# A change to a kernel

A Trainium2 kernel in raw Bass. Each change is traced through the code before it is run; then its result is given, and at the end why.

## The inputs

From the reference program:

~~~python
kernel_name = 'mk_perceiver_d2_seqx_r8_da69f1'
~~~

The reference program's inputs, by name, type and shape:

~~~text
x: float32 [2, 128, 128]
ctx_1024: float32 [2, 2048, 128]
mask_Bx1xSxS2_ff0: float32 [2, 1, 128, 2048]
L0_xattn_wq: float32 [128, 16, 8]
L0_xattn_wk: float32 [128, 16, 8]
L0_xattn_wv: float32 [128, 16, 8]
L0_xattn_wo: float32 [16, 8, 128]
L0_attn_W_dq: float32 [64, 128]
L0_attn_W_uq: float32 [128, 64]
L0_attn_W_dkv: float32 [64, 128]
L0_attn_W_uk: float32 [128, 64]
L0_attn_W_uv: float32 [128, 64]
L0_attn_W_o: float32 [128, 128]
L0_ffn_W: float32 [8, 128, 128]
L0_ffn_b: float32 [8, 128]
L0_ffn_logits: float32 [8]
L0_ffn_u: float32 [8]
L1_xattn_Wq: float32 [128, 128]
L1_xattn_Wk: float32 [128, 128]
L1_xattn_Wv: float32 [128, 128]
L1_xattn_Wo: float32 [128, 128]
L1_xattn_bo: float32 [128]
L1_attn_attn_w: float32 [384, 128]
L1_attn_attn_b: float32 [384]
L1_attn_out_w: float32 [128, 128]
L1_attn_out_b: float32 [128]
L1_ffn_router_weight: float32 [16, 128]
L1_ffn_e_bias: float32 [16]
L1_ffn_gate_w: float32 [16, 64, 128]
L1_ffn_up_w: float32 [16, 64, 128]
L1_ffn_down_w: float32 [16, 128, 64]
L1_ffn_sh_gate_w: float32 [128, 128]
L1_ffn_sh_up_w: float32 [128, 128]
L1_ffn_sh_down_w: float32 [128, 128]
~~~

## The kernel

This version passes the check below. Parts that the changes do not touch are left out, as marked.

~~~python
from contextlib import ExitStack
import numpy as np
import concourse.bass as bass
from concourse import mybir
F32 = mybir.dt.float32
BF16 = mybir.dt.bfloat16
U16 = mybir.dt.uint16
U32 = mybir.dt.uint32
I32 = mybir.dt.int32
ALU = mybir.AluOpType
ACT = mybir.ActivationFunctionType
AX = mybir.AxisListType
P = 128
B = 2
H = 16
HD = P // H
SK = 2048
NP = H // 2
NN = NP * B
KB = SK // P
PARTS = 3
SLOTS = [(0, 0), (0, 1), (0, 2), (1, 0), (1, 1), (2, 0)]
K_TIMES = [sum(kp == part for kp, _ in SLOTS) for part in range(PARTS)]
K_LOADS = 2 * PARTS
K_BASE = [sum(K_TIMES[:part]) * HD for part in range(PARTS)]
HR = len(SLOTS) * HD
HOFF = 64
VW = HD + 1
VP = 32
Q_BANK = (0, 1, 4, 5)
WARM = 36
EARLY_BANK = ((2, 3, 6, 7), (2, 3, 2, 3))
V_BANK = ((2, 3, 6, 7, 4, 5, 7, 4), (7, 6, 7, 6, 4, 5, 7, 4))
V_EARLY = (3, 4)
K_LATE = (1, 4)
U = 4
E = 16
FB = E * 64 // P
FB1 = FB + 1
GROUPS = 4
SCALE = float(HD) ** -0.5
BIG = 3.0e38
BIGHALF = 2.0e38
EPS = 1e-5
ROUTED_SCALE = 2.5
PK_A = dict(x=0, wk0=256, ident=384, wq0=512, wv0=640, wo0=768)
PK_A1_W = 512
PK_A_W = 896
PK_B = dict(wk1=0, wv1=128, wq1=256, wo1=384, w_oT=512, w_uv=640, w_uk=704, aq=768, ak=896, av=1024,
            aoT=1152, router=1280, hsel=1296, qsel=1300, sel_o=1304, bq=1322, bk=1323,
            fill=1324, nfill=1325, upper=1326)
PK_B_W = 1454
PK_C = dict(w_dq=0, w_uqT=128, w_dkv=256)
PK_C_W = 384
PK_R = dict(u=0, logits=8, bo1=16, bv=144, bout=272, ebias=400, ones=416)
PK_R_W = 544
PK_M = dict(gate=0, up=1152, down=2304)
PK_M_W = 3456
K1_BANK = (0, 1, 2, 3)
S_BANK = ((4, 5, 6, 7), (0, 1, 2, 3))
PV_BANK = (4, 0)
BACK_BANK = (5, 1)
SUF_BANK = 6
def perceiver_kernel(nc, packA, packB, packC, packR, packM, ffnW, ffnb, mask, ctxT, selq_d, rep_d, cm_d, out):
    with ExitStack() as ctx:
        def sb(name, shape, dt=F32):
            return ctx.enter_context(nc.sbuf_tensor(name, shape, dt))
        sems = {}
        def S(name):
            if name not in sems:
                sems[name] = ctx.enter_context(nc.semaphore(name))
            return sems[name]
        bank = ctx.enter_context(nc.psum_tensor("bank", [P, 8, 512], F32))
        kscr = nc.dram_tensor("k_scratch", (2, B, PARTS, H, HD, SK), BF16, kind="Internal").ap()
        wA = sb("wA", [P, PK_A_W])
        wB = sb("wB", [P, PK_B_W])
        wC = sb("wC", [64, PK_C_W])
        wR = sb("wR", [1, PK_R_W])
        wM = sb("wM", [P, PK_M_W])
        ctxT_s = sb("ctxT_s", [P, B * SK])
        mask_s = sb("mask_s", [P, B, SK])
        selq = sb("selq", [P, 2 * PARTS * P], BF16)
        rep = sb("rep", [PARTS * E, FB * P], BF16)
        ident_b = sb("ident_b", [P, P], BF16)
        cm = sb("cm", [P, 2, 4, P], BF16)
        kparts = sb("kparts", [P, PARTS, B * SK], BF16)
        k_rest = [sb(f"k_rest{i}", [P, 512]) for i in range(4)]
        v_all = [sb(f"v_all{l}", [P, B, KB, H, VW]) for l in range(2)]
        kpair = [sb(f"kpair{i}", [P, SK], BF16) for i in range(U)]
        q_rows = sb("q_rows", [P, NP, B * P], BF16)
        q_rest = sb("q_rest", [P, B * P])
        q_parts = sb("q_parts", [P, PARTS, B * P], BF16)
        q_exp = [sb(f"q_exp{i}", [P, P], BF16) for i in range(2)]
        mx = [sb(f"mx{i}", [P, 4, 2]) for i in range(2)]
        negm = [sb(f"negm{i}", [P, 2]) for i in range(2)]
        m_rows = [sb(f"m_rows{i}", [P, P], BF16) for i in range(2)]
        probs = sb("probs", [P, 4, 512])
        o_sb = [sb(f"o_sb{i}", [P, P]) for i in range(2)]
        o_rec = sb("o_rec", [P, B, H])
        onorm = sb("onorm", [P, B, P])
        oT = sb("oT", [P, B * P])
        x = wA[:, 0:B * P].rearrange("p (b d) -> p b d", b=B)
        st = sb("st", [P, B, 6])
        mv = sb("mv", [P, B, 2])
        ve = sb("ve", [P, B])
        mhalf = sb("mhalf", [P, B])
        y0 = sb("y0", [P, B])
        yt = sb("yt", [P, B])
        rstd = sb("rstd", [P, B])
        xn = sb("xn", [P, B, P])
        xnT = sb("xnT", [P, B * P])
        dead_v = v_all[0][:, :, :, :, :].rearrange("p b k h w -> p (b k h w)")
        kexp = dead_v[:, 0:B * 4 * P].rearrange("p (b j k) -> p b j k", b=B, j=4)
        qexp = dead_v[:, B * 4 * P + B * H * VP:2 * B * 4 * P + B * H * VP].rearrange("p (b g q) -> p b g q", b=B, g=4)
        v32 = dead_v[:, B * 4 * P:B * 4 * P + B * H * VP].rearrange("p (b h w) -> p b h w", b=B, h=H)
        s_sb = sb("s_sb", [P, 2 * 4, 512])
        wide = mask_s[:, :, :].rearrange("p b (w n) -> p (b w) n", n=512)
        o_flat = wide[:, 4:6, :]
        q_s = sb("q_s", [P, B, P])
        k_s = sb("k_s", [P, B, P])
        bq_s = sb("bq_s", [P, 1])
# ... lines 122 to 148 left out
        r_v8 = sb("r_v8", [P, B, 8])
        r_top = sb("r_top", [P, B, 8])
        r_top4 = sb("r_top4", [P, B, 8])
        r_mr = sb("r_mr", [P, B, 8])
        r_gm = sb("r_gm", [P, B, 8])
        r_msk = sb("r_msk", [P, B, E])
        r_mr2 = sb("r_mr2", [P, B, E])
        r_sum = sb("r_sum", [P, B])
        comb = sb("comb", [P, B, E])
        comb_rest = sb("comb_rest", [P, B, E])
        comb_parts = sb("comb_parts", [P, B, PARTS, E], BF16)
        combT = sb("combT", [PARTS * E, B * P], BF16)
        f_t = s_sb[:, :, :].rearrange("p w n -> p (w n)")[:, 0:FB1 * 256].rearrange("p (f t) -> p f t", t=256)
        f_h = dead_v[:, 0:FB1 * 256].rearrange("p (f t) -> p f t", t=256)
        f_a = kpair[0][:, :].bitcast(F32)[:, 0:512].rearrange("p (i t) -> p i t", i=2)
        f_c = wide[:, 0:4, :].rearrange("p w (i t) -> p (w i) t", t=256)
        def A_(k, w=P):
            return wA[:, PK_A[k]:PK_A[k] + w]
        def B_(k, w=P):
            return wB[:, PK_B[k]:PK_B[k] + w]
        def C_(k):
            return wC[:, PK_C[k]:PK_C[k] + P]
        def R_(k, w=P):
            return wR[0:1, PK_R[k]:PK_R[k] + w]
        ident = A_("ident")
        ones_row = R_("ones")
        sel_o = B_("sel_o", 18)
        WK = [A_("wk0"), B_("wk1")]
        WV = [A_("wv0"), B_("wv1")]
        WQ = [A_("wq0"), B_("wq1")]
        WO = [A_("wo0"), B_("wo1")]
        def heads_ps(b):
            return bank[:, 7 - b, 256:256 + H * 9].rearrange("p (h c) -> p h c", c=9)
        def s_max_of(b):
            v = s_neg[:, b, :].rearrange("p (j r) -> p j r", j=4)[:, :, 0:P]
            return v.rearrange("p j (g r) -> p g j r", r=32)[:, :, :, 0]
        def r_bank(k):
            return 2 if k % 2 else 7
        def k_bank(l, c):
            return K1_BANK[c] if l else 4 + c
        def load_head(eng, l, p, b, u, a):
            for kp in range(PARTS):
                times = K_TIMES[kp]
                row = a * HOFF + K_BASE[kp]
                src = kscr[l, b, kp, p * 2 + a:p * 2 + a + 1, :, :].rearrange("h d t -> (h d) t")
                src = src.unsqueeze(1).to_broadcast([HD, times, SK])
                eng.dma_start(kpair[u][row:row + times * HD, :], src).then_inc(S(f"k_loaded{u}"), 16)
        block = ctx.enter_context(nc.Block())
        @block.sync
        def _(sp):
            sp.dma_start(wA[:, 0:PK_A1_W], packA[:, 0:PK_A1_W]).then_inc(S("in_A"), 16)
            sp.dma_start(ctxT_s[:, 0:1024], ctxT[:, 0:1024]).then_inc(S("in_ctx0"), 16)
            sp.dma_start(wA[:, PK_A1_W:PK_A_W], packA[:, PK_A1_W:PK_A_W]).then_inc(S("in_A2"), 16)
            sp.dma_start(ctxT_s[:, 1024:2048], ctxT[:, 1024:2048]).then_inc(S("in_ctx1"), 16)
            sp.dma_start(selq[:, :].bitcast(U16), selq_d).then_inc(S("in_selq"), 16)
            for c in range(2, 4):
                sp.dma_start(ctxT_s[:, c * 1024:(c + 1) * 1024], ctxT[:, c * 1024:(c + 1) * 1024]) \
                    .then_inc(S(f"in_ctx{c}"), 16)
            for b in range(B):
                sp.dma_start(mask_s[:, b, :], mask[b, 0, :, :]).then_inc(S(f"in_mask{b}"), 16)
            def store_k(l, b, half):
                sp.wait_ge(S("k_low"), 8 * l + 4 * b + 2 * half + 2)
                t = half * SK // 2
                for kp in range(PARTS):
                    sp.dma_start(kscr[l, b, kp, :, :, t:t + SK // 2],
                                 kparts[:, kp, b * SK + t:b * SK + t + SK // 2]).then_inc(S(f"k_stored{b}"), 16)
            def load_k(l, p, b, u):
                for a in range(2):
                    load_head(sp, l, p, b, u, a)
            def cross_k(l, n):
                if n % NP == 0:
                    sp.wait_ge(S(f"k_stored{n // NP}"), 16 * 2 * PARTS * (l + 1))
                if l or n >= U:
                    sp.wait_ge(S("b_done"), 8 * (NN * l + n - U + 1))
                load_k(l, n % NP, n // NP, n % U)
            for half in range(2):
                store_k(0, 0, half)
            sp.wait_ge(S("k_stored0"), 16 * 2 * PARTS)
            sp.wait_ge(S("k_ones"), U)
            load_head(sp, 0, 0, 0, 0, 0)
            for n in range(1, 3):
                cross_k(0, n)
            sp.dma_start(wB[:, :], packB).then_inc(S("in_B"), 16)
            for n in range(3, 6):
                cross_k(0, n)
            for half in range(2):
                store_k(0, 1, half)
                cross_k(0, 6 + half)
            sp.dma_start(biases[:, :, :].rearrange("p k d -> p (k d)"),
                         packR[0:1, PK_R["bo1"]:PK_R["bo1"] + 3 * P].to_broadcast([P, 3 * P])).then_inc(S("in_bias"), 16)
            sp.dma_start(wC[:, :], packC).then_inc(S("in_C"), 16)
            for n in range(8, NN):
                cross_k(0, n)
            sp.dma_start(wM[:, :], packM).then_inc(S("in_M"), 16)
            sp.dma_start(rep[:, :].bitcast(U16), rep_d).then_inc(S("in_M"), 16)
            sp.dma_start(cm[:, :, :, :].rearrange("p t c k -> p (t c k)").bitcast(U16), cm_d).then_inc(S("in_M"), 16)
            sp.wait_ge(S("idx"), 1)
            idx = sp.value_load(gidx[0:1, 0:1], min_val=0, max_val=7)
            sp.dma_start(wsel[:, :], ffnW[bass.ds(idx, 1), :, :]).then_inc(S("in_sel"), 16)
            sp.dma_start(bsel[:, :], ffnb[bass.ds(idx, 1), :].to_broadcast([P, P])).then_inc(S("in_sel"), 16)
            for half in range(2):
                store_k(1, 0, half)
            for n in range(6):
                cross_k(1, n)
            for half in range(2):
                store_k(1, 1, half)
                cross_k(1, 6 + half)
            for n in range(8, NN):
                cross_k(1, n)
            sp.wait_ge(S("y_ready"), 2)
            sp.dma_start(out.rearrange("b t d -> t b d"), x).then_inc(S("out_done"), 16)
            sp.wait_ge(S("out_done"), 16)
        @block.gpsimd
        def _(pool):
            pool.memset(mhalf[:, :], -0.5).then_inc(S("mhalf"), 1)
            two_ones = float(np.array([0x3F80, 0x3F80], np.uint16).view(np.float32)[0])
            for i in range(U):
                pool.memset(kpair[i][:, :].bitcast(F32), two_ones).then_inc(S("k_ones"), 1)
            def norm(ph):
                pool.wait_ge(S(f"{ph}_var"), 1)
                pool.tensor_tensor(y0[:, :], ve[:, :], mhalf[:, :], ALU.pow).then_inc(S(f"{ph}_y0"), 1)
            def prep_k(l, c):
                pool.wait_ge(S("k_mid"), 4 * l + c + 1)
                cols = slice(c * 512, (c + 1) * 512)
                pool.tensor_tensor(kparts[:, 2, cols], k_rest[c][:, :], kparts[:, 1, cols], ALU.subtract) \
                    .then_inc(S("k_low"), 1)
            def split_k(l, i):
                cols = slice((4 + i) * 512, (5 + i) * 512)
                done = 3 * (4 * l + i)
                pool.wait_ge(S("k_staged"), 4 * l + i + 1)
                pool.wait_ge(S("k_low"), 8 * l + 4 + i)
                if l and i == 0:
                    pool.wait_ge(S("k_stored1"), 16 * 2 * PARTS)
                pool.tensor_copy(kparts[:, 0, cols], s_sb[:, i, :]).then_inc(S("k_pool"), 1)
                pool.wait_ge(S("k_pool"), done + 1)
                pool.tensor_tensor(k_rest[i][:, :], s_sb[:, i, :], kparts[:, 0, cols], ALU.subtract) \
                    .then_inc(S("k_pool"), 1)
                pool.wait_ge(S("k_pool"), done + 2)
                pool.tensor_copy(kparts[:, 1, cols], k_rest[i][:, :]).then_inc(S("k_pool"), 1)
                pool.wait_ge(S("k_pool"), done + 3)
                pool.tensor_tensor(kparts[:, 2, cols], k_rest[i][:, :], kparts[:, 1, cols], ALU.subtract) \
                    .then_inc(S("k_low"), 1)
            def cross(l):
                g0 = NN * l
                for i in range(4 - K_LATE[l]):
                    split_k(l, i)
                for n in range(NN):
                    g = g0 + n
                    m3 = m_rows[n % 2][:, :].rearrange("q (a r) -> q a r", a=2)
                    pool.wait_ge(S("neg_done"), g + 1)
                    if g >= 2:
                        pool.wait_ge(S("qe_rows"), g - 1)
                    pool.tensor_copy(m3[:, :, HR], negm[n % 2][:, :]).then_inc(S("m_high"), 1)
                    pool.wait_ge(S("m_high"), g + 1)
                    pool.tensor_tensor(m3[:, :, HR + 1], negm[n % 2][:, :], m3[:, :, HR], ALU.subtract) \
                        .then_inc(S("m_rows"), 1)
                    if n < K_LATE[l]:
                        split_k(l, 4 - K_LATE[l] + n)
            def self_attention(l):
                if l:
                    pool.wait_ge(S("v32"), 2)
                    pool.wait_ge(S("in_bias"), 16)
                    v = v32[:, :, :, 0:HD]
                    bias = biases[:, 1, :].rearrange("p (h d) -> p h d", h=H).unsqueeze(1)
                    pool.tensor_tensor(v, v, bias.to_broadcast([P, B, H, HD]), ALU.add).then_inc(S("v_biased"), 1)
                pool.wait_ge(S("q_s"), l + 1)
                for b in range(B):
                    pool.tensor_tensor(qexp[:, b, :, :], q_s[:, b, :].unsqueeze(1).to_broadcast([P, 4, P]),
                                       B_("hsel", 4).unsqueeze(2).to_broadcast([P, 4, P]), ALU.mult) \
                        .then_inc(S("qexp"), 1)
            pool.wait_ge(S("mhalf"), 1)
# ... lines 320 to 331 left out
            pool.wait_ge(S("v32_zero"), 1)
            pool.memset(v32[:, :, :, HD:HD + 1], 1.0).then_inc(S("v32_ones"), 1)
            norm("n1")
            self_attention(0)
# ... lines 336 to 346 left out
        def _(act):
            act.dma_start(wR[:, :], packR).then_inc(S("in_R"), 16)
            chain = [0]
            def link(ins):
                chain[0] += 1
                ins.then_inc(S("act_link"), 1)
                act.wait_ge(S("act_link"), chain[0])
            def copy(dst, src, scale=1.0):
                return act.activation(dst, src, ACT.Copy, scale=scale)
            def prep_k(l, c):
                act.wait_ge(S("k_proj"), 4 * l + c + 1)
                if l and c == 0:
                    act.wait_ge(S("k_stored0"), 16 * 2 * PARTS)
                copy(kparts[:, 0, c * 512:(c + 1) * 512], bank[:, k_bank(l, c), :]).then_inc(S("k_high"), 1)
            def stage_k(l, i):
                act.wait_ge(S("k_ramp"), 4 * l + i + 1)
                copy(s_sb[:, i, :], bank[:, EARLY_BANK[l][i], :]).then_inc(S("k_staged"), 1)
            def prep_v(l, c):
                act.wait_ge(S("v_proj"), 8 * l + c + 1)
                copy(v_all[l][:, c // 4, c % 4 * 4:c % 4 * 4 + 4, :, 0:HD],
                     bank[:, V_BANK[l][c], :].rearrange("p (k h d) -> p k h d", k=4, h=H)).then_inc(S("v_copied"), 1)
            def norm(ph):
                act.wait_ge(S(f"{ph}_xnTp"), 1)
                copy(xnT[:, :], bank[:, 0, 0:256]).then_inc(S(f"{ph}_xnT"), 1)
            def query(l):
                act.wait_ge(S("q_proj"), l + 1)
                copy(q_parts[:, 0, :], bank[:, 1, 0:256], SCALE).then_inc(S("q_high"), 1)
            def put_rows(l, k):
                act.wait_ge(S("q_placed"), l + 1)
                copy(q_rows[:, 2 * k:2 * k + 2, :], bank[:, Q_BANK[k], :].rearrange("p (i q) -> p i q", i=2)) \
                    .then_inc(S("q_rows"), 1)
            def cross(l):
                g0 = NN * l
                def put_qe(n):
                    act.wait_ge(S("qe_rows"), g0 + n + 1)
                    copy(q_exp[n % 2][:, :], bank[:, 6, 0:P]).then_inc(S("qe_put"), 1)
                def take_o(n):
                    act.wait_ge(S("pv_done"), 4 * (g0 + n + 1))
                    copy(o_sb[n % 2][:, :], bank[:, 7, 0:P]).then_inc(S("o_taken"), 1)
                def exp_unit(n, j):
                    act.wait_ge(S("b_done"), 8 * (g0 + n) + j + 1)
                    if j % 2 == 0 and 4 * (g0 + n) + j // 2 >= 2:
                        act.wait_ge(S("pv_done"), 4 * (g0 + n) + j // 2 - 1)
                    act.activation(probs[:, j % 4, :], bank[:, 4 + j % 2, :], ACT.Exp).then_inc(S("exp_done"), 1)
                k1_after = {(14, 7): 0, (15, 2): 1, (15, 4): 2, (15, 6): 3}
                if l:
                    for k in range(2):
                        put_rows(l, k)
                else:
                    act.wait_ge(S("gum_sum"), 1)
                    act.activation(gum[:, 33:34], gum[:, 32:33], ACT.Ln).then_inc(S("gum_lse"), 1)
                    act.wait_ge(S("gum_lse"), 1)
                    act.activation(gum[:, 62:63], gum[:, 33:34], ACT.Exp, scale=-1.0)
                for c in range(V_EARLY[l], 8):
                    prep_v(l, c)
                put_qe(0)
                for n in range(NN):
                    for j in range(8):
                        exp_unit(n, j)
                        if j == 1 and n:
                            take_o(n - 1)
                        if j == 5 and n + 1 < NN:
                            put_qe(n + 1)
                        if l == 0 and (n, j) in k1_after:
                            prep_k(1, k1_after[n, j])
                take_o(NN - 1)
                act.wait_ge(S("oT_p"), l + 1)
                copy(oT[:, :], bank[:, 0, 0:256]).then_inc(S("oT"), 1)
            def self_attention(l):
# ... lines 416 to 423 left out
                    copy(k_s[:, :, :], wide_k).then_inc(S("k_s"), 1)
                    copy(q_s[:, :, :], wide_q, SCALE).then_inc(S("q_s"), 1)
                act.wait_ge(S("v_self"), l + 1)
                act.wait_ge(S("v32_ones"), 1)
                copy(v32[:, :, :, 0:HD], bank[:, 3, 0:256].rearrange("p (b h d) -> p b h d", b=B, d=HD)) \
                    .then_inc(S("v32"), 1)
                def exp_fill(b):
                    act.wait_ge(S("s_neg"), 2 * l + b + 1)
                    act.activation(e_fill[:, b, :].rearrange("p (g j) -> p g j", g=4),
                                   s_max_of(b), ACT.Exp,
                                   bias=B_("fill", 1)).then_inc(S("e_fill"), 1)
                def exp_group(b, g):
                    act.wait_ge(S("st_done"), 8 * l + 4 * b + g + 1)
                    act.activation(s_sb[:, 4 * b + g, :], bank[:, S_BANK[b][g], :], ACT.Exp).then_inc(S("s_exp"), 1)
                def flat(b):
                    act.wait_ge(S("pv_self"), 8 * l + 4 * b + 4)
                    copy(o_flat[:, b, :], bank[:, PV_BANK[b], :]).then_inc(S("o_flat"), 1)
                act.wait_ge(S("neg_t"), 2 * l + 1)
                copy(s_row[:, 0, :, :].rearrange("p j q -> p (j q)"), bank[:, S_BANK[0][3], :]).then_inc(S("s_row"), 1)
                if l:
                    exp_fill(0)
                for g in range(4):
                    exp_group(0, g)
                if l:
                    exp_fill(1)
                for g in range(4):
                    exp_group(1, g)
                for b in range(B):
                    flat(b)
                if l:
                    act.wait_ge(S("attT_p"), 1)
                    copy(attT[:, :], bank[:, 3, 0:256]).then_inc(S("attT"), 1)
            act.wait_ge(S("in_R"), 16)
            link(act.activation(gum[:, 0:8], R_("u", 8), ACT.Ln))
            act.activation(gum[:, 8:16], gum[:, 0:8], ACT.Ln, scale=-1.0).then_inc(S("gum_ln"), 1)
            act.wait_ge(S("gum_shift"), 1)
            act.activation(gum[:, 24:32], gum[:, 16:24], ACT.Exp).then_inc(S("gum_exp"), 1)
            for c in range(3):
                prep_k(0, c)
            norm("n0")
            prep_k(0, 3)
            query(0)
            for i in range(4):
                stage_k(0, i)
            act.wait_ge(S("in_mask1"), 16)
            act.activation(probs[:, :, :].rearrange("p w n -> p (w n)"), mask_s[:, 1, :], ACT.Abs,
                           accum_out=flag_f[:, 1:2]).then_inc(S("mask1_sum"), 1)
            for k in range(2):
                put_rows(0, k)
            for c in range(V_EARLY[0]):
                prep_v(0, c)
            act.wait_ge(S("k_stored0"), 16 * 2 * PARTS)
            act.wait_ge(S("k_ones"), U)
            load_head(act, 0, 0, 0, 0, 1)
            cross(0)
            for c in range(2):
                prep_v(1, c)
            norm("n1")
            self_attention(0)
            for c in range(2, 4):
                prep_v(1, c)
            for i in range(2):
                stage_k(1, i)
            norm("n2")
            for i in range(2, 4):
                stage_k(1, i)
            norm("n3")
            query(1)
            cross(1)
            norm("n4")
            self_attention(1)
            norm("n5")
            act.wait_ge(S("r_logits"), 1)
            act.activation(r_e[:, :, :], bank[:, 1, 0:2 * E].rearrange("p (b e) -> p b e", b=B),
                           ACT.Exp, scale=-1.0).then_inc(S("r_exp"), 1)
            def tanh(f):
                act.wait_ge(S("f_done"), f + 1)
                act.activation(f_t[:, f, :], bank[:, 3 + f % 4, 0:256], ACT.Tanh, scale=0.5) \
                    .then_inc(S("f_tanh"), 1)
            for f in range(4):
                tanh(f)
            act.wait_ge(S("combT_p"), 1)
            copy(combT[:, :], bank[0:PARTS * E, 2, 0:256]).then_inc(S("combT"), 1)
            for f in range(4, FB1):
                tanh(f)
                if f - 4 < FB // 2:
                    act.wait_ge(S("rep_done"), f - 3)
                    copy(f_c[:, 2 * f - 8:2 * f - 6, :], bank[:, r_bank(f - 4), :].rearrange("p (i t) -> p i t", i=2)) \
                        .then_inc(S("f_weight"), 1)
        @block.vector
        def _(dve):
            chain = [0]
            def link(ins):
                chain[0] += 1
                ins.then_inc(S("dve_link"), 1)
                dve.wait_ge(S("dve_link"), chain[0])
            V = nc.vector
            for i in range(2):
                V.memset(m_rows[i][:, :], 0.0).then_inc(S("m_zero"), 1)
                V.memset(v_all[i][:, :, :, :, HD:VW], 1.0).then_inc(S("v_zero"), 1)
            V.memset(ones_sq[:, :], 1.0)
            V.memset(r_gs[:, :, :], -BIG)
# ... lines 526 to 528 left out
            def fold(step):
                dve.wait_ge(S(f"fold{step}"), 1)
                if step == 1:
                    V.tensor_copy(w_g[:, :], bank[:, 4, 0:P])
                    V.tensor_copy(w_gT[:, :], bank[:, 4, P:2 * P])
                    V.tensor_copy(v_eff[:, :], bank[0:64, 4, 2 * P:3 * P]).then_inc(S("fold1_c"), 1)
                elif step == 2:
                    V.tensor_copy(wv_eff[:, :], bank[:, 5, 0:P])
                    V.tensor_copy(k_effT[:, :], bank[0:64, 5, P:2 * P]).then_inc(S("fold2_c"), 1)
                else:
                    V.tensor_copy(wk_eff[:, :], bank[:, 4, 0:P]).then_inc(S("fold3_c"), 1)
# ... lines 540 to 558 left out
            def prep_k(l, c):
                k = 4 * l + c
                cols = slice(c * 512, (c + 1) * 512)
                dve.wait_ge(S("k_high"), k + 1)
                V.tensor_tensor(k_rest[c][:, :], bank[:, k_bank(l, c), :], kparts[:, 0, cols], ALU.subtract) \
                    .then_inc(S("k_rest1"), 1)
                dve.wait_ge(S("k_rest1"), k + 1)
                V.tensor_copy(kparts[:, 1, cols], k_rest[c][:, :]).then_inc(S("k_mid"), 1)
            def query(l):
                dve.wait_ge(S("q_high"), l + 1)
                link(V.scalar_tensor_tensor(q_rest[:, :], bank[:, 1, 0:256], SCALE, q_parts[:, 0, :],
                                            ALU.mult, ALU.subtract))
                link(V.tensor_copy(q_parts[:, 1, :], q_rest[:, :]))
                V.tensor_tensor(q_parts[:, 2, :], q_rest[:, :], q_parts[:, 1, :], ALU.subtract) \
                    .then_inc(S("q_split"), 1)
            def choose():
                dve.wait_ge(S("gum_lse"), 1)
                link(V.tensor_scalar(gum[:, 36:44], gum[:, 16:24], gum[:, 33:34], None, ALU.subtract))
                dve.wait_ge(S("gum_ln"), 1)
                link(V.tensor_tensor(gum[:, 44:52], gum[:, 36:44], gum[:, 8:16], ALU.subtract))
                link(V.max(gum[:, 52:60], gum[:, 44:52]))
                V.max_index(gidx[:, :], gum[:, 52:60], gum[:, 44:52]).then_inc(S("idx"), 1)
            def put_rows(l, k):
                dve.wait_ge(S("q_placed"), l + 1)
                V.tensor_copy(q_rows[:, 2 * k:2 * k + 2, :],
                              bank[:, Q_BANK[k], :].rearrange("p (i q) -> p i q", i=2)).then_inc(S("q_rows2"), 1)
            def cross(l):
                g0 = NN * l
                def maxima(n, w):
                    dve.wait_ge(S("a_done"), 4 * (g0 + n) + w + 1)
                    V.tensor_reduce(mx[n % 2][:, w, :], bank[:, 2 * (w % 2):2 * (w % 2) + 2, :], AX.X, ALU.max) \
                        .then_inc(S("max_done"), 1)
                def negate(n):
                    dve.wait_ge(S("max_done"), 4 * (g0 + n + 1))
                    if g0 + n >= 2:
                        dve.wait_ge(S("m_rows"), g0 + n - 1)
                    V.tensor_reduce(negm[n % 2][:, :], mx[n % 2][:, :, :].rearrange("p w a -> p a w"), AX.X, ALU.max,
                                    negate=True).then_inc(S("neg_done"), 1)
                def divide():
                    dve.wait_ge(S("o_heads"), g0 + NN)
                    for b in range(B):
                        V.reciprocal(o_rec[:, b, :], heads_ps(b)[:, :, HD]).then_inc(S("o_rec"), 1)
                    for b in range(B):
                        dve.wait_ge(S("o_rec"), B * l + b + 1)
                        V.tensor_tensor(onorm[:, b, :].rearrange("p (h d) -> p h d", h=H), heads_ps(b)[:, :, 0:HD],
                                        o_rec[:, b, :].unsqueeze(2).to_broadcast([P, H, HD]), ALU.mult) \
                            .then_inc(S("o_div"), 1)
                if l:
                    for k in range(2, 4):
                        put_rows(l, k)
                for w in range(4):
                    maxima(0, w)
                negate(0)
                for w in range(2):
                    maxima(1, w)
                for n in range(NN):
                    if n + 1 < NN:
                        maxima(n + 1, 2)
                        maxima(n + 1, 3)
                    elif l == 0:
                        prep_k(1, 1)
                        prep_k(1, 2)
                    if n + 1 < NN:
                        negate(n + 1)
                    if l == 0 and n == 2:
                        choose()
                    if n + 2 < NN:
                        maxima(n + 2, 0)
                        maxima(n + 2, 1)
                    elif l == 0:
                        prep_k(1, 0 if n + 1 < NN else 3)
                divide()
                if l == 0:
                    fold(1)
                for b in range(B):
                    dve.wait_ge(S("o_out"), 2 * l + b + 1)
                    last = V.tensor_tensor(x[:, b, :], bank[:, 1 + b, 0:P], x[:, b, :], ALU.add)
                link(last)
            def self_attention(l, within=None):
                heads4 = B_("hsel", 4).unsqueeze(2).to_broadcast([P, 4, P])
                def expand_k(b):
                    dve.wait_ge(S("k_s"), l + 1)
                    V.tensor_tensor(kexp[:, b, :, :], k_s[:, b, :].unsqueeze(1).to_broadcast([P, 4, P]), heads4,
                                    ALU.mult).then_inc(S("kexp"), 1)
                def s_max(b):
                    dve.wait_ge(S("sa_done"), 2 * l + b + 1)
                    neg = s_max_of(b)
                    if l == 0 and b == 0:
                        dve.wait_ge(S("neg_zero"), 1)
                    for i in range(2):
# ... lines 649 to 655 left out
                def finish(b):
                    if l:
                        dve.wait_ge(S("suf"), 1)
                        dve.wait_ge(S("e_fill"), b + 1)
                        w = H * VW
                        suf = bank[:, SUF_BANK, b * w:(b + 1) * w].rearrange("p (h c) -> p h c", c=VW)
                        link(V.tensor_tensor(o_fill[:, b, :, :], suf,
                                             e_fill[:, b, :].unsqueeze(2).to_broadcast([P, H, VW]), ALU.mult))
                    dve.wait_ge(S("o_back"), 2 * l + b + 1)
                    o = bank[:, BACK_BANK[b], :].rearrange("p (h w) -> p h w", w=VP)
                    if l:
                        link(V.tensor_tensor(o_fill[:, b, :, :], o_fill[:, b, :, :], o[:, :, 0:VW], ALU.add))
                        o = o_fill[:, b, :, :]
                    link(V.reciprocal(s_rec[:, b, :], o[:, :, HD]))
                    V.tensor_tensor(att[:, b, :].rearrange("p (h d) -> p h d", h=H), o[:, :, 0:HD],
                                    s_rec[:, b, :].unsqueeze(2).to_broadcast([P, H, HD]), ALU.mult) \
                        .then_inc(S("att"), 1)
                for b in range(B):
                    expand_k(b)
                for b in range(B):
                    s_max(b)
                dve.wait_ge(S("neg_t"), 2 * l + 2)
                V.tensor_copy(s_row[:, 1, :, :].rearrange("p j q -> p (j q)"), bank[:, S_BANK[1][3], :]).then_inc(S("s_row"), 1)
                if within:
                    within()
                for b in range(B):
                    finish(b)
                dve.wait_ge(S("att"), 2 * l + 2)
                if l == 0:
                    link(V.tensor_tensor(x[:, :, :], att[:, :, :], x[:, :, :], ALU.add))
                else:
                    dve.wait_ge(S("att_out"), 1)
                    link(V.tensor_tensor(x[:, :, :], bank[:, 4, 0:256].rearrange("p (b d) -> p b d", b=B), x[:, :, :],
                                         ALU.add))
            dve.wait_ge(S("in_R"), 16)
            link(V.tensor_reduce(gum[:, 34:35], R_("logits", 8), AX.X, ALU.max))
            V.tensor_scalar(gum[:, 16:24], R_("logits", 8), gum[:, 34:35], None, ALU.subtract) \
                .then_inc(S("gum_shift"), 1)
            def gum_sum():
                dve.wait_ge(S("gum_exp"), 1)
                V.tensor_reduce(gum[:, 32:33], gum[:, 24:32], AX.X, ALU.add).then_inc(S("gum_sum"), 1)
            dve.wait_ge(S("in_A"), 16)
            norm("n0", gum_sum)
            for c in range(4):
                prep_k(0, c)
            query(0)
            dve.wait_ge(S("in_mask0"), 16)
            V.tensor_scalar(s_sb[:, 4:8, :].rearrange("p w n -> p (w n)"), mask_s[:, 0, :], 0.0, None, ALU.not_equal,
                            ALU.add, accum_out=flag_f[:, 0:1])
            for k in range(2, 4):
                put_rows(0, k)
            dve.wait_ge(S("mask1_sum"), 1)
            V.tensor_scalar(flag_f[:, 2:3], flag_f[:, 1:2], 0.0, None, ALU.not_equal).then_inc(S("flag_rows"), 1)
            dve.wait_ge(S("flag_sum"), 1)
            V.tensor_copy(flag_i[:, :], bank[0:1, 7, 0:1]).then_inc(S("flag"), 1)
            cross(0)
            def add_bias(bias, ready):
                ready()
                link(V.tensor_tensor(x[:, :, :], x[:, :, :], bias.unsqueeze(1).to_broadcast([P, B, P]), ALU.add))
            def n1_before():
                fold(2)
            def n1_after():
                fold(3)
            norm("n1", n1_before, n1_after)
            self_attention(0)
            norm("n2")
            dve.wait_ge(S("n2_xn"), B)
            add_bias(bsel[:, :], lambda: dve.wait_ge(S("in_sel"), 32))
            dve.wait_ge(S("ff_out"), 1)
            link(V.tensor_tensor(x[:, :, :], bank[:, 1, 0:256].rearrange("p (b d) -> p b d", b=B), x[:, :, :], ALU.add))
            norm("n3")
            query(1)
            add_bias(biases[:, 0, :], lambda: dve.wait_ge(S("in_bias"), 16))
            cross(1)
            V.tensor_scalar(bq_s[:, :], B_("bq", 1), SCALE, None, ALU.mult).then_inc(S("bq_s"), 1)
            norm("n4")
            self_attention(1, lambda: add_bias(biases[:, 2, :], lambda: None))
            norm("n5")
            dve.wait_ge(S("r_exp"), 1)
            link(V.tensor_scalar(r_e[:, :, :], r_e[:, :, :], 1.0, None, ALU.add))
            link(V.reciprocal(r_sc[:, :, :], r_e[:, :, :]))
            link(V.tensor_tensor(r_scb[:, :, :], r_sc[:, :, :],
                                 bank[:, 1, 64:64 + E].unsqueeze(1).to_broadcast([P, B, E]), ALU.add))
            g4 = r_scb[:, :, :].rearrange("p b (g k) -> p (b g) k", k=4)
            V.tensor_tensor(r_six[:, :, 0:3], g4[:, :, 0:3], g4[:, :, 1:4], ALU.add)
            V.tensor_tensor(r_six[:, :, 3:5], g4[:, :, 0:2], g4[:, :, 2:4], ALU.add)
            link(V.tensor_tensor(r_six[:, :, 5:6], g4[:, :, 0:1], g4[:, :, 3:4], ALU.add))
            link(V.tensor_reduce(r_gs[:, :, 0:4], r_six[:, :, :].rearrange("p (b g) s -> p b g s", b=B), AX.X, ALU.max))
            for b in range(B):
                last = V.max(r_v8[:, b, :], r_gs[:, b, :])
            link(last)
            link(V.tensor_copy(r_top[:, :, 0:2], r_v8[:, :, 0:2]))
            for b in range(B):
                last = V.match_replace(r_mr[:, b, :], r_top[:, b, :], r_gs[:, b, :], BIG)
            link(last)
            link(V.tensor_scalar(r_gm[:, :, :], r_mr[:, :, :], BIGHALF, None, ALU.is_ge))
            link(V.tensor_tensor(r_msk[:, :, :].rearrange("p b (g k) -> p b g k", k=4),
                                 r_scb[:, :, :].rearrange("p b (g k) -> p b g k", k=4),
                                 r_gm[:, :, 0:4].unsqueeze(3).to_broadcast([P, B, GROUPS, 4]), ALU.mult))
            link(V.tensor_scalar(r_msk[:, :, :], r_msk[:, :, :], 0.0, None, ALU.add))
            for b in range(B):
                last = V.max(r_v8[:, b, :], r_msk[:, b, :])
            link(last)
# ... lines 759 to 767 left out
            link(V.tensor_scalar(r_sum[:, :], r_sum[:, :], ROUTED_SCALE, None, ALU.mult))
            link(V.tensor_tensor(comb[:, :, :], r_mr2[:, :, :], r_sum[:, :].unsqueeze(2).to_broadcast([P, B, E]),
                                 ALU.mult))
            link(V.tensor_copy(comb_parts[:, :, 0, :], comb[:, :, :]))
# ... lines 772 to 791 left out
        def _(pe):
            T = nc.tensor
            def mm(out_, lhsT, rhs, start=True, stop=True, **kw):
                return T.matmul(out_, lhsT=lhsT, rhs=rhs, start=start, stop=stop, **kw)
            def prep_k(l, c):
                if l == 0:
                    pe.wait_ge(S(f"in_ctx{c // 2}"), 16)
                mm(bank[:, k_bank(l, c), :], WK[l], ctxT_s[:, c * 512:(c + 1) * 512]).then_inc(S("k_proj"), 1)
            def early_k(l, i):
                if l == 0:
                    pe.wait_ge(S(f"in_ctx{2 + i // 2}"), 16)
                    if i >= 2:
                        pe.wait_ge(S("k_rest1"), i + 1)
                elif i >= 2:
                    pe.wait_ge(S("k_staged"), 4 + i - 1)
                mm(bank[:, EARLY_BANK[l][i], :], WK[l], ctxT_s[:, (4 + i) * 512:(5 + i) * 512]).then_inc(S("k_ramp"), 1)
            def v_tile(out_, l, t):
                return mm(out_, ctxT_s[:, t * P:(t + 1) * P], WV[l])
            def prep_v(l, c):
                used = [i for i in range(c) if V_BANK[l][i] == V_BANK[l][c]]
                if used:
                    pe.wait_ge(S("v_copied"), 8 * l + used[-1] + 1)
                for i in range(4):
                    last = v_tile(bank[:, V_BANK[l][c], i * P:(i + 1) * P], l, 4 * c + i)
                last.then_inc(S("v_proj"), 1)
            def transpose_xn(ph):
                for b in range(B):
                    pe.wait_ge(S(f"{ph}_xn"), b + 1)
                    last = T.transpose(bank[:, 0, b * P:(b + 1) * P], xn[:, b, :], ident)
                last.then_inc(S(f"{ph}_xnTp"), 1)
            def norm(ph):
                transpose_xn(ph)
                pe.wait_ge(S(f"{ph}_xnT"), 1)
            def query(l):
                mm(bank[:, 1, 0:256], WQ[l], xnT[:, :]).then_inc(S("q_proj"), 1)
            def place_q():
                for i in range(2):
                    for s in range(PARTS):
                        for g in range(4):
                            r = slice(32 * g, 32 * g + 32)
                            o = (i * PARTS + s) * P
                            last = mm(bank[:, Q_BANK[g], i * 256:(i + 1) * 256], selq[r, o:o + P],
                                      q_parts[r, s, :], start=(s == 0), stop=(s == PARTS - 1))
                last.then_inc(S("q_placed"), 1)
            def cross(l, masked):
                g0 = NN * l
                def put_exp(n):
                    pe.wait_ge(S("m_rows"), g0 + n + 1)
                    if g0 + n:
                        pe.wait_ge(S("qe_put"), g0 + n)
                    mm(bank[:, 6, 0:P], m_rows[n % 2][:, :], ident_b[:, :], stop=False)
                    mm(bank[:, 6, 0:P], ident_b[:, :], q_rows[:, n % NP, (n // NP) * P:(n // NP + 1) * P], start=False) \
                        .then_inc(S("qe_rows"), 1)
                def a_ready(n, w):
                    if w == 0:
                        pe.wait_ge(S(f"k_loaded{n % U}"), K_LOADS * 16 * ((g0 + n) // U + 1))
                    if 4 * (g0 + n) + w >= 2:
                        pe.wait_ge(S("max_done"), 4 * (g0 + n) + w - 1)
                def a_head(n, w, a):
                    rows, keys = slice(a * HOFF, (a + 1) * HOFF), slice(w * 512, (w + 1) * 512)
                    o = bank[:, 2 * (w % 2) + a, :]
                    last = mm(o, q_rows[rows, n % NP, (n // NP) * P:(n // NP + 1) * P], kpair[n % U][rows, keys],
                              stop=not masked)
                    if masked:
                        last = mm(o, ident, mask_s[:, n // NP, keys], start=False)
                    return last
                def b_unit(n, j):
                    k, a = j // 2, j % 2
                    rows = slice(a * HOFF, (a + 1) * HOFF)
                    if j == 0:
                        pe.wait_ge(S("qe_put"), g0 + n + 1)
                    if n == 0 and j < 2:
                        pe.wait_ge(S("v_copied"), 8 * (l + 1))
                    if 8 * (g0 + n) + j >= 2:
                        pe.wait_ge(S("exp_done"), 8 * (g0 + n) + j - 1)
                    for t in range(4):
                        c = 4 * k + t
                        o = bank[:, 4 + j % 2, t * P:(t + 1) * P]
                        last = mm(o, kpair[n % U][rows, c * P:(c + 1) * P], q_exp[n % 2][rows, :], stop=not masked)
                        if masked:
                            last = mm(o, mask_s[:, n // NP, c * P:(c + 1) * P], ident, start=False)
                    last.then_inc(S("b_done"), 1)
                def pv_group(n, k):
                    if k == 0 and g0 + n:
                        pe.wait_ge(S("o_taken"), g0 + n)
                    pe.wait_ge(S("exp_done"), 8 * (g0 + n) + 2 * k + 2)
                    for t in range(4):
                        for a in range(2):
                            row = (2 * a + t % 2) * 32
                            last = mm(bank[row:row + VW, 7, 0:P], v_all[l][:, n // NP, 4 * k + t, n % NP * 2 + a, :],
                                      probs[:, 2 * (k % 2) + a, t * P:(t + 1) * P],
                                      start=(k == 0 and t < 2), stop=(k == KB // 4 - 1 and t >= 2))
                    last.then_inc(S("pv_done"), 1)
                def heads(n):
                    if g0 + n == 0:
                        pe.wait_ge(S("in_B"), 16)
                    pe.wait_ge(S("o_taken"), g0 + n + 1)
                    mm(heads_ps(n // NP)[:, n % NP * 2:n % NP * 2 + 2, :], o_sb[n % 2][:, :], sel_o) \
                        .then_inc(S("o_heads"), 1)
                k1_at = {(14, 3): 0, (15, 0): 1, (15, 1): 2, (15, 2): 3}
# ... lines 892 to 902 left out
                for n in range(NN):
                    for k in range(4):
                        an, aw = (n + 1, 2 + k) if k < 2 else (n + 2, k - 2)
                        if k == 3 and n + 1 < NN:
                            put_exp(n + 1)
                        b_unit(n, 2 * k)
# ... lines 909 to 912 left out
                        b_unit(n, 2 * k + 1)
                        if k == 1 and n:
                            heads(n - 1)
                        if l == 0 and (n, k) in k1_at:
                            if n + 1 < NN:
                                pe.wait_ge(S("max_done"), 4 * NN)
# ... lines 919 to 947 left out
            def self_attention(l):
# ... lines 949 to 961 left out
                def group(g):
                    return slice(32 * g, 32 * g + 32)
                def mask(b, t, groups):
                    for c in range(4):
                        for g in groups:
                            mm(bank[group(c), S_BANK[b][g], :].rearrange("p (j k) -> p j k", j=4),
                               ident_b[group(g), group(g)], cm[group(g), t, c, :].unsqueeze(1).to_broadcast([32, 4, P]),
                               stop=False)
                def scores(b):
                    if b:
                        pe.wait_ge(S("q_s"), l + 1)
                        pe.wait_ge(S("v32"), l + 1)
                    mask(b, 0, range(4))
                    pe.wait_ge(S("q_s"), l + 1)
                    pe.wait_ge(S("kexp"), 2 * l + b + 1)
                    for g in range(4):
                        last = mm(bank[:, S_BANK[b][g], :], q_s[group(g), b, :],
                                  kexp[group(g), b, :, :].rearrange("p j k -> p (j k)"), start=False)
                    last.then_inc(S("sa_done"), 1)
                def neg_rows(b):
                    pe.wait_ge(S("s_neg"), 2 * l + b + 1)
                    for j in range(4):
                        last = T.transpose(bank[:, S_BANK[b][3], j * P:(j + 1) * P],
                                           s_neg[:, b, j * P:(j + 1) * P], ident)
                    last.then_inc(S("neg_t"), 1)
                def turned(b):
                    pe.wait_ge(S("k_s"), l + 1)
                    pe.wait_ge(S("qexp"), 2 * l + b + 1)
                    mask(b, 1, range(3))
                    for g in range(4):
                        if g == 3:
                            pe.wait_ge(S("s_row"), 2 * l + b + 1)
                            mask(b, 1, range(3, 4))
                        mm(bank[:, S_BANK[b][g], :], k_s[group(g), b, :],
                           qexp[group(g), b, :, :].rearrange("p j q -> p (j q)"), start=False, stop=False)
                def subtract(b):
                    for g in range(4):
                        mm(bank[:, S_BANK[b][g], :], ones_sq[group(g), :],
                           s_row[group(g), b, :, :].rearrange("p j q -> p (j q)"), start=False)                             .then_inc(S("st_done"), 1)
                def values(b, g):
                    if g == 0 and b == 0:
                        pe.wait_ge(S("v_biased"), 1) if l else pe.wait_ge(S("v32"), 1)
                    pe.wait_ge(S("s_exp"), 8 * l + 4 * b + g + 1)
                    for t in range(4):
                        last = mm(bank[t * 32:(t + 1) * 32, PV_BANK[b], g * P:(g + 1) * P], v32[:, b, 4 * g + t, :],
                                  s_sb[:, 4 * b + g, t * P:(t + 1) * P])
                    last.then_inc(S("pv_self"), 1)
                def back(b):
                    pe.wait_ge(S("o_flat"), 2 * l + b + 1)
                    for g in range(4):
                        last = T.transpose(bank[:, BACK_BANK[b], g * P:(g + 1) * P], o_flat[:, b, g * P:(g + 1) * P], ident)
                    last.then_inc(S("o_back"), 1)
# ... lines 1014 to 1067 left out
            pe.wait_ge(S("idents"), 1)
            entries = pe.value_load(flag_i[0:1, 0:1], min_val=0, max_val=P * B * SK)
            with pe.If(entries > 0):
                cross(0, True)
# ... lines 1072 to 1107 left out
            def inner(f):
                if f >= 4:
                    pe.wait_ge(S("f_inner"), f - 3)
                o = bank[:, 3 + f % 4, :]
                for k, c in (("gate", 0), ("up", 256)):
                    w = wM[:, PK_M[k] + f * P:PK_M[k] + (f + 1) * P]
                    last = mm(o[:, c:c + 256], w, xnT[:, :])
                last.then_inc(S("f_done"), 1)
            def weights(k):
                if k >= 2:
                    pe.wait_ge(S("f_weight"), k - 1)
                for i in range(2):
                    last = mm(bank[:, r_bank(k), i * 256:(i + 1) * 256],
                              rep[:, (2 * k + i) * P:(2 * k + i + 1) * P], combT[:, :])
                last.then_inc(S("rep_done"), 1)
            def down(f, first, final):
                pe.wait_ge(S("f_scaled"), f + 1) if f < FB else pe.wait_ge(S("f_inner"), FB1)
                for b in range(B):
                    last = mm(bank[:, b, 0:P], f_h[:, f, b * P:(b + 1) * P],
                              wM[:, PK_M["down"] + f * P:PK_M["down"] + (f + 1) * P], start=first, stop=final)
                return last
# ... lines 1129 to 1131 left out
            for b in range(B):
                last = mm(bank[0:PARTS * E, 2, b * P:(b + 1) * P], comb_parts[:, b, :, :].rearrange("p s e -> p (s e)"),
                          ident_b[:, :])
            last.then_inc(S("combT_p"), 1)
# ... lines 1136 to 1146 left out
def constants():
    one = np.uint16(0x3F80)
    selq = np.zeros((P, 2, PARTS, P), np.uint16)
    for h in range(H):
        for kp, qp in SLOTS:
            for d in range(HD):
                selq[h * HD + d, h // 2 % 2, qp, (h % 2) * HOFF + K_BASE[kp] + d * K_TIMES[kp] + qp] = one
    sel_o = np.zeros((P, 2, 9), np.float32)
    for t in range(4):
# ... lines 1156 to 1159 left out
    for h in range(H):
        hsel[h * HD:(h + 1) * HD, h % 4] = 1.0
        qsel[h * HD:(h + 1) * HD, h // 4] = SCALE
    rep = np.zeros((PARTS, E, FB * P), np.uint16)
    for e in range(E):
        rep[:, e, e * 64:(e + 1) * 64] = one
    rep = rep.reshape(PARTS * E, FB * P)
    fill = np.full((P, 1), -10000.0, np.float32)
    fill[P - 1] = -BIG
# ... lines 1169 to 1171 left out
    cm = np.tile(cm.reshape(32, 8 * P), (4, 1)).astype(np.uint16)
    return cm, fill, later.T.astype(np.float32), selq.reshape(P, 2 * PARTS * P), sel_o.reshape(P, 18), hsel, qsel, rep
def kernel(**inp):
    import concourse.bacc as bacc
# ... lines 1176 to 1180 left out
    packA = np.concatenate([x[0], x[1], f["L0_xattn_wk"].reshape(P, P), ident, f["L0_xattn_wq"].reshape(P, P),
                            f["L0_xattn_wv"].reshape(P, P), f["L0_xattn_wo"].reshape(P, P)], axis=1)
    aw = f["L1_attn_attn_w"].reshape(H, 3, HD, P)
    ab = f["L1_attn_attn_b"].reshape(H, 3, HD)
    aq, ak, av = (aw[:, i].reshape(P, P).T for i in range(3))
    bq, bk, bv = (ab[:, i].reshape(P) for i in range(3))
# ... lines 1187 to 1194 left out
    packM = np.concatenate([f["L1_ffn_gate_w"].reshape(E * 64, P).T, f["L1_ffn_sh_gate_w"].T,
                            f["L1_ffn_up_w"].reshape(E * 64, P).T, f["L1_ffn_sh_up_w"].T,
                            down.reshape(FB1, P, P).transpose(1, 0, 2).reshape(P, FB1 * P)], axis=1)
    ctxT = f["ctx_1024"].reshape(B * SK, P).T
    ins = dict(packA=packA, packB=packB, packC=packC, packR=packR, packM=packM, ffnW=f["L0_ffn_W"], ffnb=f["L0_ffn_b"],
               mask=f["mask_Bx1xSxS2_ff0"], ctxT=ctxT, selq_d=selq, rep_d=rep, cm_d=cm)
    nc = bacc.Bacc("TRN2", target_bir_lowering=False, num_devices=1)
    arrays, args = {}, []
    for name, a in ins.items():
        a = np.ascontiguousarray(a)
        arrays["in_" + name] = a
        args.append(nc.dram_tensor("in_" + name, a.shape, mybir.dt.from_np(a.dtype), kind="ExternalInput").ap())
    out = nc.dram_tensor("out_0", (B, P, P), F32, kind="ExternalOutput").ap()
# ... lines 1208 to 1211 left out
~~~

## The check

Each version is built for the chip and then run in the instruction-level simulator with its race detector on. The run must end, and the outputs must be finite and agree with the reference within bounds. A version can fail by a data race, a semaphore race, a deadlock, NaN or inf, wrong values, a read of memory that it has not written, or a refusal by the build. The simulator fills memory that was never written with NaN and refuses most reads of bytes that still belong to an earlier tile.

## Change 1, to the kernel above

~~~diff
--- before.py
+++ after.py
@@ -71,6 +71,7 @@
                 sems[name] = ctx.enter_context(nc.semaphore(name))
             return sems[name]
         bank = ctx.enter_context(nc.psum_tensor("bank", [P, 8, 512], F32))
+        kfirst = nc.dram_tensor("k_first_rows", (2 * HD, PARTS, SK), BF16, kind="Internal").ap()
         kscr = nc.dram_tensor("k_scratch", (2, B, PARTS, H, HD, SK), BF16, kind="Internal").ap()
         wA = sb("wA", [P, PK_A_W])
         wB = sb("wB", [P, PK_B_W])
@@ -193,6 +194,12 @@
                 src = kscr[l, b, kp, p * 2 + a:p * 2 + a + 1, :, :].rearrange("h d t -> (h d) t")
                 src = src.unsqueeze(1).to_broadcast([HD, times, SK])
                 eng.dma_start(kpair[u][row:row + times * HD, :], src).then_inc(S(f"k_loaded{u}"), 16)
+        def first_head(eng, a):
+            for kp in range(PARTS):
+                times = K_TIMES[kp]
+                row = a * HOFF + K_BASE[kp]
+                src = kfirst[a * HD:(a + 1) * HD, kp, :].unsqueeze(1).to_broadcast([HD, times, SK])
+                eng.dma_start(kpair[0][row:row + times * HD, :], src).then_inc(S("k_loaded0"), 16)
         block = ctx.enter_context(nc.Block())
         @block.sync
         def _(sp):
@@ -216,16 +223,18 @@
                 for a in range(2):
                     load_head(sp, l, p, b, u, a)
             def cross_k(l, n):
-                if n % NP == 0:
+                if n % NP == (l == 0 and n < NP):
                     sp.wait_ge(S(f"k_stored{n // NP}"), 16 * 2 * PARTS * (l + 1))
                 if l or n >= U:
                     sp.wait_ge(S("b_done"), 8 * (NN * l + n - U + 1))
                 load_k(l, n % NP, n // NP, n % U)
-            for half in range(2):
-                store_k(0, 0, half)
-            sp.wait_ge(S("k_stored0"), 16 * 2 * PARTS)
+            store_k(0, 0, 0)
+            sp.wait_ge(S("k_low"), 4)
+            sp.dma_start(kfirst, kparts[0:2 * HD, :, 0:SK]).then_inc(S("k_first"), 16)
+            store_k(0, 0, 1)
+            sp.wait_ge(S("k_first"), 16)
             sp.wait_ge(S("k_ones"), U)
-            load_head(sp, 0, 0, 0, 0, 0)
+            first_head(sp, 0)
             for n in range(1, 3):
                 cross_k(0, n)
             sp.dma_start(wB[:, :], packB).then_inc(S("in_B"), 16)
@@ -468,13 +477,13 @@
             act.wait_ge(S("in_mask1"), 16)
             act.activation(probs[:, :, :].rearrange("p w n -> p (w n)"), mask_s[:, 1, :], ACT.Abs,
                            accum_out=flag_f[:, 1:2]).then_inc(S("mask1_sum"), 1)
+            act.wait_ge(S("k_ones"), U)
+            act.wait_ge(S("k_first"), 16)
+            first_head(act, 1)
             for k in range(2):
                 put_rows(0, k)
             for c in range(V_EARLY[0]):
                 prep_v(0, c)
-            act.wait_ge(S("k_stored0"), 16 * 2 * PARTS)
-            act.wait_ge(S("k_ones"), U)
-            load_head(act, 0, 0, 0, 0, 1)
             cross(0)
             for c in range(2):
                 prep_v(1, c)
@@ -702,12 +711,12 @@
             dve.wait_ge(S("in_mask0"), 16)
             V.tensor_scalar(s_sb[:, 4:8, :].rearrange("p w n -> p (w n)"), mask_s[:, 0, :], 0.0, None, ALU.not_equal,
                             ALU.add, accum_out=flag_f[:, 0:1])
-            for k in range(2, 4):
-                put_rows(0, k)
             dve.wait_ge(S("mask1_sum"), 1)
             V.tensor_scalar(flag_f[:, 2:3], flag_f[:, 1:2], 0.0, None, ALU.not_equal).then_inc(S("flag_rows"), 1)
             dve.wait_ge(S("flag_sum"), 1)
             V.tensor_copy(flag_i[:, :], bank[0:1, 7, 0:1]).then_inc(S("flag"), 1)
+            for k in range(2, 4):
+                put_rows(0, k)
             cross(0)
             def add_bias(bias, ready):
                 ready()
~~~

### Trace

1. Hunks in order.
 - New DRAM tensor `kfirst`, shape (16, 3, 2048) BF16.
 - New helper `first_head(eng, a)`: three DMAs from `kfirst` into `kpair[0]`, each adding 16 to `k_loaded0`.
 - SP `cross_k`: the condition guarding the `k_stored` wait changes. The SP prologue stores half 0, waits for `k_low` 4, writes `kfirst` (semaphore `k_first`), stores half 1, then loads head 0 from `kfirst`.
 - ACT: the head 1 load moves ahead of `put_rows(0, 0..1)` and `prep_v(0, 0..2)`. Its `k_stored0` wait becomes a `k_first` wait.
 - DVE: `put_rows(0, 2..3)` (banks 4, 5, `q_rows`, `q_rows2`) moves behind the `flag_sum` wait and the `flag_i` copy.

2. Is `kfirst` written from finished bytes? The source is `kparts[0:2 * HD, :, 0:SK]`: partitions 0..15, three parts, columns 0..2047. `prep_k(0, c)` for c = 0, 1, 2, 3 fills columns 0..511, 512..1023, 1024..1535 and 1536..2047. The chain per c is `k_high` (ACT, part 0), `k_mid` (DVE, part 1), `k_low` (Pool, part 2). `sp.wait_ge(S("k_low"), 4)` covers all four. Pool's fourth increment follows its wait for `k_mid` 4, which follows `k_high` 4, so all three parts have landed. Source and destination shapes are both [16, 3, 2048]. A DMA from SBUF to DRAM is a legal route.

3. Are the rows the right ones? `kscr[l, b, kp, h, d, t]` received partition h*8+d, so heads 0 and 1 are partitions 0..7 and 8..15. `kfirst[a * HD:(a + 1) * HD, kp, :]` names exactly head a. After `unsqueeze(1)` and the broadcast the order is d, repeat, t. With `K_TIMES` = 3, 2, 1 and `K_BASE` = 0, 24, 40, the destination rows are 0..23, 24..39, 40..47 for a = 0, and 64..87, 88..103, 104..111 for a = 1. Row K_BASE + d*times + repeat agrees with the `selq` index. The DRAM source carries the broadcast and the SBUF side steps partitions only through dim 0, so the DMA rule on partitions holds.

4. Is the DRAM read ordered after the DRAM write? The Trainium skill's DMA page says issue order on a queue does not order a later read after an earlier write, and that the full completion count does. Both readers wait: `sp.wait_ge(S("k_first"), 16)` and `act.wait_ge(S("k_first"), 16)`. One DMA alone increments `k_first`, so no other increment can fill the 16.

5. `k_loaded0` counting: three DMAs from SP and three from ACT give 96. PE's n = 0 wait is `K_LOADS * 16 * 1` = 96, which needs all six. The next increments come from `cross_k(0, 4)`, which waits for `b_done` 8, and `b_done` follows PE's n = 0 work. The value 96 therefore cannot mix generations. The memset of `kpair[0]` is closed by `k_ones` 4 on both issuers.

6. The odd condition `n % NP == (l == 0 and n < NP)`, run by hand.
 - l = 0, n = 1: the right side is True and 1 == True holds, so it waits for `k_stored0` 96.
 - n = 2..7: no wait, but SP has already passed it.
 - n = 8: the right side is False and 0 == False holds, so it waits for `k_stored1` 96.
 - n = 9..15: none.
 - l = 1: False always, so it waits at n = 0 (`k_stored0` 192) and n = 8 (`k_stored1` 192).
 
 The call for n = 0 at l = 0 does not exist in either version. Each half issues three stores, so 96 means both halves landed before n = 1 reads `kscr`.

7. Who overwrites `kparts` while the new DMA may still be reading? In layer 1, ACT's `prep_k(1, 0)` writes part 0, columns 0..511. Its printed wait is `k_stored0` 96, which does not count the `kfirst` read. ACT itself, however, waited for `k_first` 16 before `cross(0)`, and `prep_k(1, ...)` sits inside or after that. DVE writes part 1 only after `k_high`, and Pool writes part 2 only after `k_mid`, so both inherit the order. `split_k` writes columns 2048 and up, outside the new read. The `kfirst` buffer is written once.

8. The removed ACT wait for `k_stored0`: did anything on ACT rest on it? ACT no longer reads `kscr`. Its next overwrite of those `kparts` columns has its own wait for 96. Layer 1's stores to `k_stored0` need `k_low` 10, hence `prep_k(1, 0)`, which follows that wait. No later increment can satisfy it early.

9. Can ACT's earlier wait hang? ACT now needs `k_first` before `put_rows` and `prep_v`. `k_first` needs SP past `k_low` 2 and 4. SP's earlier instructions are unwaited loads. `k_low` 4 needs ACT `prep_k(0, 3)`, DVE `prep_k(0, 3)` and Pool's share. ACT's share precedes `query(0)`. DVE's share precedes its `query(0)` and does not need `q_rows` or `v_copied`. Pool's calls are in the left-out lines 320 to 331, but `split_k(0, 0)` waits for `k_low` 4, so they come before it. No edge returns to ACT's delayed instructions in the printed code.

10. DVE's move. It now runs: mask 0 count, wait `mask1_sum`, nonzero test with `flag_rows`, wait `flag_sum`, copy of `bank[0:1, 7, 0:1]` with `flag`, then `put_rows(0, 2)` and `put_rows(0, 3)`. Does PE need `q_rows2` before issuing the flag matmul? If so, DVE waits for `flag_sum` while PE waits for `q_rows2`. The PE order lies in left-out lines 1014 to 1067 and 892 to 902. The printed parts place the flag load before `cross(0, ...)`. Banks 4 and 5 are first reused by V chunks 4 and 5, while `V_EARLY[0]` = 3 keeps chunks 3 to 7 in ACT's `cross`. The three early chunks use banks 2, 3 and 6, so none of them needs banks 4 or 5 freed.

11. The opposite danger: `flag` formerly implied that `put_rows` was done on DVE, and now it does not. PE reads `q_rows` pairs 4..7 from n = 4 and overwrites banks 4 and 5. Those need a wait on `q_rows2`; the semaphore exists and layer 1 has no flag to lean on, but the waiting line is left out. DVE's `cross(0)` does run `maxima` after `put_rows`, so `max_done` from n = 0 implies those rows for later units. Chunks 4 and 5 writing banks 4 and 5 rest on the unprinted wait.

12. Does `flag_rows` still cover `flag_f` column 0? The accumulator is written by the preceding DVE instruction, and `flag_rows` rides on the next one. The Trainium skill's PSUM page calls the VectorE queue strict FIFO, and its VectorE page says the next op starts after the pipe drains. The two copies formerly between them are gone, but the test reads column 1, written by ACT under `mask1_sum`, so no same-engine read of a fresh result appears. The moved copies read banks 4 and 5 and write `q_rows`, disjoint from `flag_i`.

13. Weighing: nothing printed fails. The riskiest new access is the `kfirst` read by ACT, closed by `act.wait_ge(S("k_first"), 16)`; its mirror, the later overwrite of `kparts`, is closed by the same line. The residual risk is the DVE reorder against unprinted PE waits, as a deadlock or a race on banks 4 and 5. The forecast is a pass.

Verdict before the run: it passes the check (chance of passing: 84 in 100).

### Result

The version passed the check.

## Why change 1 passed

A near version failed with a data race:

~~~text
RaceCondition: Single-core race (core 0)
READ(k_scratch) without proper synchronization with prior op WRITE(k_scratch) that updates k_stored0 to 64, but this READ only waited on k_stored0 >= 48. Both are SDMA packets (numbered per (queue, engine) ring, over the whole run, in the order their producers registered them): prior is packets on HWDGE queue of SP (qSPDynamicHW) engines 0,1,2,3,4,5,6,7,8,9,10,11,12,13,14,15 (#13 on engine 0); current is packets on HWDGE queue of SP (qSPDynamicHW) engines 0,1,2,3,4,5,6,7 (#19 on engine 0): the two DMAs spray these bytes over their engines differently (or the simulator does not know which engin [cut]
[cut]
~~~

From that version to this one:

~~~diff
--- before.py
+++ after.py
@@ -224,5 +224,5 @@
                     load_head(sp, l, p, b, u, a)
             def cross_k(l, n):
-                if n % NP == 0:
+                if n % NP == (l == 0 and n < NP):
                     sp.wait_ge(S(f"k_stored{n // NP}"), 16 * 2 * PARTS * (l + 1))
                 if l or n >= U:
~~~

The change removes SP's prologue wait `sp.wait_ge(S("k_stored0"), 16 * 2 * PARTS)`, because head 0 now comes from `kfirst`. Unit n = 1 still reads `kscr`, and at l = 0 `cross_k` is first called with n = 1.

The condition `n % NP == (l == 0 and n < NP)` is true there (1 == True), so SP waits for 16 * 2 * 3 = 96, all six stores of batch 0. It is also true at n = 8, and at n = 0 and 8 in layer 1.

The near version keeps `if n % NP == 0:`. No call with n = 0 exists at l = 0, so nothing waits for `k_stored0` before n = 1. Its message names exactly that: a READ of `k_scratch` unordered with the WRITE that takes `k_stored0` to 64, the fourth store, first of half 1. The credited 48 likely comes from the `k_first` wait: that DMA follows the first three stores, and the DMA page says a semaphore write lands after earlier writes of its SDMA engine.

The deciding rule is on the DMA page: a DMA that reads what an earlier one wrote needs that one's completion wait; sharing a queue is no substitute. The message agrees. On the chip the near version could load stale keys (not run).

The trace in hindsight. The forecast was right. Step 6 decided it by running the condition by hand: a wait for 96 at l = 0, n = 1, before the first `kscr` read. Step 4 applied the same rule to `kfirst`.

No step's conclusion is shown false. Step 12, however, quotes only half of the VectorE page: the page adds that the drain is not a data-visibility fence and that an op that is not held starts earlier, so the drain does not prove that the accumulator write has landed. Steps 9, 10 and 11 rested partly on left-out lines: Pool's first `prep_k` calls, and PE's waits on `q_rows2` and the flag matmul. The pass settles, in the simulator, that the moved `put_rows` neither deadlocks nor races on banks 4 and 5, and that `flag_rows` right behind the accumulator write raises no complaint. It settles nothing about the chip for step 12.

To carry over. When a prologue wait is removed because its neighbouring load takes another source, find the next DMA that reads the old DRAM buffer and evaluate by hand whether its guard fires on the first index the loop really uses.
